# A change to a kernel

A Trainium2 kernel in raw Bass. Each change is traced through the code before it is run; then its result is given, and at the end why.

## The inputs

The reference program's inputs, by name, type and shape:

~~~text
x: float32 [2708, 512]
adj: float32 [2708, 2708]
L0_gnn_W: float32 [512, 512]
L0_gnn_b: float32 [512]
L1_gnn_W_Q: float32 [512, 512]
L1_gnn_W_K: float32 [512, 512]
L1_gnn_W_V: float32 [512, 512]
L2_gnn_Wq: float32 [512, 512]
L2_gnn_bq: float32 [512]
L2_gnn_Wk: float32 [512, 512]
L2_gnn_bk: float32 [512]
L2_gnn_Wv: float32 [512, 512]
L2_gnn_bv: float32 [512]
L3_gnn_W: float32 [512, 512]
L3_gnn_b: float32 [512]
~~~

## The kernel

This version passes the check below. Parts that the changes do not touch are left out, as marked.

~~~python
from contextlib import ExitStack
import concourse.bass as bass
from concourse import mybir
F32 = mybir.dt.float32
F16 = mybir.dt.float16
BF16 = mybir.dt.bfloat16
I32 = mybir.dt.int32
ACT = mybir.ActivationFunctionType
ALU = mybir.AluOpType
AX = mybir.AxisListType
RMAX = bass.bass_isa.ReduceOp.max
P = 128
N = 2708
D = 512
KD = D // P
TILES = -(-N // P)
NP = TILES * P
TAIL = N - (TILES - 1) * P
CHUNKS = -(-N // 512)
# ... lines 20 to 25 stand in the diff
DEG_EPS = 1e-8
RSQRT_D = float(D) ** -0.5
FIRST, LAST = 2, TILES - 2
def width(c):
    return min(512, N - 512 * c)
def blocks(g):
    return range(4 * g, min(4 * g + 4, TILES))
def at_least(engine, semaphore, value):
    if not isinstance(value, int) or value > 0:
        engine.wait_ge(semaphore, value)
def over_tiles(engine, body, first=0, end=TILES):
    for t in range(first, FIRST):
        body(t, t % 2)
    with engine.Fori(FIRST, LAST - 1, 2) as t:
        body(t, 0)
        body(t + 1, 1)
# ... lines 42 to 49 stand in the diff
    with ctx:
        def sb(name, shape, dt=F32):
            return ctx.enter_context(nc.sbuf_tensor(name, shape, dt))
        def sem(name):
            return ctx.enter_context(nc.semaphore(name))
        xrow = sb("xrow", [P, TILES, D])
        xT = sb("xT", [P, 2, KD, NP], F16)
        v16 = sb("v16", [P, 2, TILES, D], F16)
        arow = sb("arow", [P, 2, NP])
# ... lines 59 to 66 stand in the diff
        upd = sb("upd", [P, D])
# ... lines 68 to 74 stand in the diff
        bound = sb("bound", [P, 8])
        scale = sb("scale", [P, 8])
        inv = sb("inv", [P, 8])
# ... lines 78 to 81 left out
        vq = sb("vq", [P, KD + 1])
        deg = sb("deg", [P, TILES])
        rabs = sb("rabs", [P, TILES])
# ... lines 85 to 91 left out
        const = sb("const", [P, 4])
# ... lines 93 to 95 left out
        tiny = sb("tiny", [P, 8])
        st6 = sb("st6", [P, 6])
        mv = sb("mv", [P, 2])
        vareps = sb("vareps", [P, 1])
# ... lines 100 to 114 stand in the diff
        small_in = sem("small_in")
        x_in = sem("x_in")
        a0_in = [sem(f"a0_in{i}") for i in range(2)]
# ... lines 118 to 121 left out
        job_done = sem("job_done")
        job_taken = sem("job_taken")
        bounds_set = sem("bounds_set")
        bounds_all = sem("bounds_all")
# ... lines 126 to 130 left out
        summed_abs = sem("summed_abs")
        summed = sem("summed")
        pow_wanted = sem("pow_wanted")
        pow_done = sem("pow_done")
        phase_done = sem("phase_done")
# ... lines 136 to 141 stand in the diff
                    return sem(f"L{l}_{what}")
                self.x_staged = named("x_staged")
                self.x_turned = named("x_turned")
# ... lines 145 to 155 left out
                self.norm_step = named("norm_step")
                self.var_ready = named("var_ready")
                self.rstd_ready = named("rstd_ready")
# ... lines 159 to 164 stand in the diff
                    self.scores_ready = named("scores_ready")
                    self.scores_taken = named("scores_taken")
# ... lines 167 to 175 left out
            engine.wait_ge(phase_done, 4 * phase)
        def cols3(ap):
# ... lines 178 to 184 stand in the diff
            for i, b in enumerate((b0, bv2, b3)):
                sp.dma_start(bias[:, i, :], b.partition_broadcast(P)).then_inc(small_in, 16)
            sp.wait_ge(pads_zero, 3)
            sp.dma_start(xrow[:, 0:TILES - 1, :],
                         x[0:N - TAIL, :].rearrange("(t p) n -> p t n", p=P)).then_inc(x_in, 16)
            sp.dma_start(xrow[0:TAIL, TILES - 1, :], x[N - TAIL:N, :]).then_inc(x_in, 16)
            for t in range(2):
                sp.dma_start(arow[:, t, 0:N], adj[t * P:(t + 1) * P, :]).then_inc(a0_in[t], 16)
            def first_row(t):
                return t * P if isinstance(t, int) else sp.snap(t * P)
            def first_pass(t, s):
                row0 = first_row(t)
                at_least(sp, summed_abs, t - 1)
                at_least(sp, summed, t - 1)
                if isinstance(t, int) and t == TILES - 1:
# ... lines 200 to 210 stand in the diff
                    rows = TAIL if isinstance(t, int) and t == TILES - 1 else P
                    row0 = first_row(t)
                    for h, (c0, c1) in enumerate(((0, 512 * HALF), (512 * HALF, N))):
                        if isinstance(t, int) and t < 2:
                            if l == 0:
                                sp.wait_ge(summed_abs, TILES - 1 + t)
                                sp.wait_ge(summed, TILES - 1 + t)
                            else:
                                sp.wait_ge(L[l - 1].group_turned, CHUNKS * (TILES - 2 + t) + (HALF, CHUNKS)[h])
                            if l == 1:
                                sp.wait_ge(L[0].counted, TILES - 1 + t)
                        else:
                            if l == 0:
                                sp.wait_ge(me.group_lo, (t - 1) * CHUNKS)
                            else:
                                sp.wait_ge(me.group_turned, (t - 2) * CHUNKS + (HALF, CHUNKS)[h])
                        sp.dma_start(arow[0:rows, s, c0:c1], adj[bass.ds(row0, rows), c0:c1])\
                            .then_inc(me.a_in[s][h], 16)
                def store(t):
                    rows = TAIL if isinstance(t, int) and t == TILES - 1 else P
                    row0 = first_row(t)
                    sp.wait_ge(L[3].row_done, t + 1)
                    if isinstance(t, int):
                        sp.dma_start(out[t * P:t * P + rows, :], xrow[0:rows, t, :]).then_inc(out_stored, 16)
                    else:
                        sp.dma_start(out[bass.ds(row0, P), :],
                                     xrow[:, bass.ds(t, 1), :].rearrange("p a n -> p (a n)"))\
# ... lines 238 to 240 left out
                if l < 3:
                    sp.wait_ge(phase_done, 4 * (2 + 2 * l))
                    sp.dma_start(w16[:, :, :, :].rearrange("p h k n -> p (h k n)"), split_dram[V0 + l + 1])\
                        .then_inc(w16_in[l + 1], 16)
# ... lines 245 to 252 stand in the diff
                    with sp.Fori(4, LAST - 1, 2) as t:
                        for j in range(2):
                            load(t + j, j)
                            store(t + (j - 4))
                    for t in range(LAST, TILES):
                        load(t, t % 2)
                    for t in range(LAST - 4, TILES):
                        store(t)
            sp.wait_ge(out_stored, 16 * TILES)
        @block.gpsimd
        def _(pool):
            nc.gpsimd.memset(ident[:, :], 0.0).then_inc(ident_zero, 1)
            pool.wait_ge(ident_zero, 1)
            nc.gpsimd.affine_select(out=ident[:, :], in_=ident[:, :], compare_op=ALU.not_equal, fill=1.0,
                                    base=0, pattern=[[-1, P]], channel_multiplier=1).then_inc(ident_set, 1)
# ... lines 268 to 274 stand in the diff
            pool.wait_ge(bounds_set, 2)
            nc.gpsimd.partition_all_reduce(bound0[:, :], amax0[:, :], P, RMAX).then_inc(bounds_all, 1)
            end_phase(pool, 1)
            for l in LAYERS:
                def stage(t, s):
                    at_least(pool, L[l].x_turned, t - 1)
                    nc.gpsimd.tensor_copy(x_stage[s][:, :], xrow[:, bass.ds(t, 1), :].rearrange("p a n -> p (a n)"))\
                        .then_inc(L[l].x_staged, 1)
                over_tiles(pool, stage)
                end_phase(pool, 2 + 2 * l)
                with pool.Fori(0, TILES) as t:
# ... lines 286 to 290 left out
        def _(pe):
            job = [0]
            def begin_job():
                at_least(pe, job_taken, job[0] - 7)
# ... lines 295 to 297 left out
            def turn_weights(i):
                pe.wait_ge(w_in[i], 16)
                for o in range(KD):
                    b = begin_job()
                    for k in range(KD):
                        last = nc.tensor.transpose(b[:, k * P:(k + 1) * P], slot3(i)[:, k, o * P:(o + 1) * P], ident[:, :])
                    last.then_inc(job_done, 1)
            def product(left, right):
                for i in range(KD):
                    b = begin_job()
                    for k in range(KD):
                        last = nc.tensor.matmul(b[:, :], slot3(left)[:, k, i * P:(i + 1) * P], slot3(right)[:, k, :],
# ... lines 310 to 319 stand in the diff
            pe.wait_ge(small_in, 16 * 5)
            pe.wait_ge(dve_step, 1)
            b = begin_job()
            for k in range(KD):
                last = nc.tensor.matmul(b[:, :], bk_wide[:, k, :], slot3(WQ2)[:, k, :], start=(k == 0), stop=(k == KD - 1))
            last.then_inc(job_done, 1)
            b = begin_job()
            for j in range(KD + 1):
                for k in range(KD):
                    left = slot3(WK2)[:, k, j * P:(j + 1) * P] if j < KD else bk_wide[:, k, :]
                    last = nc.tensor.matmul(b[:, j:j + 1], left, bcol[:, 0, k:k + 1], start=(k == 0), stop=(k == KD - 1))
            last.then_inc(job_done, 1)
            turn_weights(WV2)
            turn_weights(W0)
            end_phase(pe, 1)
            for l in LAYERS:
                me = L[l]
                def turn_x(t, s):
                    at_least(pe, me.xT_lo, t - 1)
                    pe.wait_ge(me.x_staged, t + 1)
                    for k in range(KD):
                        last = nc.tensor.transpose(turn_bank[s][:, k * P:(k + 1) * P],
                                                   x_stage[s][:, k * P:(k + 1) * P], ident[:, :])
                    last.then_inc(me.x_turned, 1)
                def project(t, s):
                    if not (isinstance(t, int) and t == TILES - 1):
                        turn_x(t + 1, 1 - s)
                    pe.wait_ge(me.xT_lo, t + 1)
                    at_least(pe, me.v_lo, t - 1)
                    n = 0
                    for xh, wh in ((0, 0), (0, 1), (1, 0)):
                        for k in range(KD):
                            last = nc.tensor.matmul(out_bank[s][:, :], xT[:, xh, k, bass.ds(t * P, P)],
                                                    w16[:, wh, k, :], start=(n == 0), stop=(n == 3 * KD - 1))
                            n += 1
                    last.then_inc(me.v_ready, 1)
                def turn_group(t, s, g):
                    G = t * CHUNKS + g
                    at_least(pe, me.group_lo, G - 1)
# ... lines 359 to 364 left out
                    for n, k in enumerate(blocks(g)):
                        last = nc.tensor.transpose(b[:, n * P:(n + 1) * P], arow[:, s, k * P:(k + 1) * P], ident[:, :])
                    last.then_inc(me.group_turned, 1)
                def use_group(t, s, g):
                    G = t * CHUNKS + g
                    r = (2 * s + g) % RING
                    if g == 0:
                        at_least(pe, me.out_taken, t - 1)
                    pe.wait_ge(me.group_lo, G + 1)
                    for n, k in enumerate(blocks(g)):
                        for ph, vh in ((0, 0), (0, 1), (1, 0)):
# ... lines 376 to 391 stand in the diff
                    at_least(pe, me.scores_taken, t * CHUNKS + c - 2)
                    n, w = 0, width(c)
                    for qh, xh in ((0, 0), (0, 1), (1, 0)):
                        for k in range(KD):
                            last = nc.tensor.matmul(score_bank[c % 3][:, 0:w], qT[:, s, qh, k, :],
                                                    xT[:, xh, k, 512 * c:512 * c + w], start=(n == 0), stop=(n == 3 * KD - 1))
                            n += 1
                    last.then_inc(me.scores_ready, 1)
                def rows(t, s):
                    last_tile = isinstance(t, int) and t == TILES - 1
                    if is_attention[l]:
                        for c in range(CHUNKS):
                            if not last_tile:
# ... lines 405 to 412 stand in the diff
                        if g + 1 < CHUNKS:
                            turn_group(t, s, g + 1)
# ... lines 415 to 418 left out
                    pe.wait_ge(w16_in[l], 16)
                turn_x(0, 0)
# ... lines 421 to 429 stand in the diff
                    turn_group(0, 0, 0)
                over_tiles(pe, rows)
                end_phase(pe, 3 + 2 * l)
        @block.scalar
        def _(act):
            job = [0]
            def take_job(dst, factor=1.0):
                act.wait_ge(job_done, job[0] + 1)
# ... lines 438 to 477 stand in the diff
                                         ACT.Copy, scale=factor).then_inc(me.v_hi, 1)
                def group_hi(t, s, g):
# ... lines 480 to 482 left out
                    at_least(act, me.group_used, G - RING + 1)
                    w = P * len(blocks(g))
                    nc.scalar.activation(pT[:, r, 0, 0:w], turn_bank[g % 2][:, 0:w], ACT.Copy,
                                         scale=2.0 ** P_BITS if is_attention[l] else scale0[:, 1:2])\
                        .then_inc(me.group_hi, 1)
                def query_hi(t, s):
                    act.wait_ge(me.q_ready, t + 1)
                    at_least(act, me.scores_ready, (t - 1) * CHUNKS)
                    for j in range(KD):
                        if l == 2:
# ... lines 493 to 500 stand in the diff
                    nc.scalar.activation(arow[:, s, 0:N], arow[:, s, 0:N], ACT.Exp, bias=negmax[:, s:s + 1],
                                         scale=const[:, 0:1], accum_out=rowsum[:, s:s + 1]).then_inc(me.probs_ready, 1)
# ... lines 503 to 518 stand in the diff
        @block.vector
        def _(dve):
            steps = [0]
            def step(ins):
                ins.then_inc(dve_step, 1)
                steps[0] += 1
                dve.wait_ge(dve_step, steps[0])
            def powers(bound_, scale_, inv_, tops):
                w = len(tops)
                step(nc.vector.tensor_scalar(inv_[:, 0:w], bound_[:, 0:w], 2.0 ** -100, 2.0 ** 100, ALU.max, ALU.min))
                step(nc.vector.tensor_scalar(inv_[:, 0:w].bitcast(I32), inv_[:, 0:w].bitcast(I32), EXP_MASK, None,
                                             ALU.bitwise_and))
                step(nc.vector.reciprocal(scale_[:, 0:w], inv_[:, 0:w]))
                for i, top in enumerate(tops):
                    if top:
                        nc.vector.tensor_scalar(scale_[:, i:i + 1], scale_[:, i:i + 1], 2.0 ** top, None, ALU.mult)
                        step(nc.vector.tensor_scalar(inv_[:, i:i + 1], inv_[:, i:i + 1], 2.0 ** -top, None, ALU.mult))
            dve.wait_ge(small_in, 16 * 5)
            dve.wait_ge(constants_set, 2)
            for k in range(KD):
                last = nc.vector.tensor_scalar(bk_wide[:, k, :], ones[:, :], bcol[:, 1, k:k + 1], None, ALU.mult)
            step(last)
# ... lines 541 to 575 stand in the diff
            step(nc.vector.tensor_reduce(amax0[:, 1:2], rabs[:, :], AX.X, ALU.max))
            dve.wait_ge(pow_done, 1)
            nc.vector.tensor_reduce(amax0[:, 0:1], dis[:, :], AX.X, ALU.max).then_inc(bounds_set, 1)
            dve.wait_ge(bounds_all, 2)
            powers(bound0, scale0, inv0, [0, W_TOP, W_TOP])
            step(nc.vector.tensor_scalar(kz[:, :], dis[:, :], scale0[:, 0:1], 2.0 ** -25, ALU.mult, ALU.mult))
            step(nc.vector.tensor_scalar(kout[:, :], dis[:, :], inv0[:, 0:1], inv0[:, 1:2], ALU.mult, ALU.mult))
            step(nc.vector.tensor_scalar(kout[:, :], kout[:, :], inv0[:, 2:3], inv[:, V0:V0 + 1], ALU.mult, ALU.mult))
            step(nc.vector.tensor_scalar(kout[:, :], kout[:, :], 2.0 ** 25, None, ALU.mult))
            end_phase(dve, 1)
            for l in LAYERS:
                me = L[l]
                x_factor = scale0[:, 2:3] if l == 0 else 2.0 ** X_BITS
# ... lines 589 to 596 stand in the diff
                    step(nc.vector.reciprocal(invdeg[:, :], tmp[:, :]))
# ... lines 598 to 608 stand in the diff
                                                   ALU.mult, ALU.subtract).then_inc(me.v_lo, 1)
                def group_lo(t, s, g):
# ... lines 611 to 614 left out
                    nc.vector.scalar_tensor_tensor(pT[:, r, 1, 0:w], turn_bank[g % 2][:, 0:w],
                                                   2.0 ** P_BITS if is_attention[l] else scale0[:, 1:2],
                                                   pT[:, r, 0, 0:w], ALU.mult, ALU.subtract).then_inc(me.group_lo, 1)
                def query_lo(t, s):
                    dve.wait_ge(me.q_hi, t + 1)
                    if l == 2:
                        for j in range(KD):
                            last = nc.vector.tensor_scalar(upd[:, j * P:(j + 1) * P], q_bank[:, j * P:(j + 1) * P], V_SHIFT,
                                                           vq[:, j:j + 1], ALU.mult, ALU.add)
                        last.then_inc(me.q_step, 1)
                        dve.wait_ge(me.q_step, t + 1)
# ... lines 626 to 633 stand in the diff
                        dve.wait_ge(me.a_in[s][c // HALF], (t - s) * 8 + 16)
                    dve.wait_ge(me.scores_ready, t * CHUNKS + c + 1)
                    a = arow[:, s, 512 * c:512 * c + width(c)]
                    b = score_bank[c % 3][:, 0:width(c)]
                    if l == 1:
                        nc.vector.tensor_tensor(a, b, a, ALU.mult).then_inc(me.scores_taken, 1)
                    else:
                        nc.vector.scalar_tensor_tensor(a, a, const[:, 1:2], b, ALU.mult, ALU.add)\
                            .then_inc(me.scores_taken, 1)
                def chunk_max(t, s, c):
                    dve.wait_ge(me.scores_taken, t * CHUNKS + c + 1)
                    nc.vector.tensor_reduce(cmax[:, s, c:c + 1], arow[:, s, 512 * c:512 * c + width(c)], AX.X, ALU.max)\
                        .then_inc(me.max_step, 1)
                def row_max(t, s):
                    n = t * TILE_STEPS + CHUNKS
                    dve.wait_ge(me.max_step, n)
                    top = tiny[:, 1:2]
                    nc.vector.tensor_reduce(top, cmax[:, s, :], AX.X, ALU.max).then_inc(me.max_step, 1)
                    dve.wait_ge(me.max_step, n + 1)
                    if l == 1:
                        nc.vector.tensor_scalar(negmax[:, s:s + 1], top, const[:, 0:1], -1.0, ALU.mult, ALU.mult)\
                            .then_inc(me.rowmax_ready, 1)
                        return
                    r, r_all, logit_max = tiny[:, 2:3], tiny[:, 3:4], tiny[:, 4:5]
                    nc.vector.scalar_tensor_tensor(junk[:, 0:D], row(xrow, t), 1.0, ubk[:, :], ALU.mult, ALU.mult,
                                                   accum_out=r).then_inc(me.max_step, 1)
                    dve.wait_ge(me.max_step, n + 2)
                    nc.vector.tensor_tensor(r_all, r, vq[:, KD:KD + 1], ALU.add).then_inc(me.max_step, 1)
                    dve.wait_ge(me.max_step, n + 3)
                    nc.vector.tensor_scalar(logit_max, top, const[:, 0:1], r_all, ALU.mult, ALU.add)\
# ... lines 664 to 668 left out
                def update(t, s):
# ... lines 670 to 676 left out
                    if is_attention[l]:
# ... lines 678 to 683 left out
                        if l == 2:
                            norm_step(nc.vector.tensor_tensor(y[:, :], y[:, :], bias[:, 1, :], ALU.add))
                    elif l == 0:
                        nc.vector.scalar_tensor_tensor(y[:, :], acc, kout[:, bass.ds(t, 1)], row(xrow, t), ALU.mult, ALU.add)\
                            .then_inc(me.out_taken, 1)
                        dve.wait_ge(me.out_taken, t + 1)
                        norm_step(nc.vector.tensor_tensor(y[:, :], y[:, :], bias[:, 0, :], ALU.add))
                    else:
                        norm_step(nc.vector.tensor_tensor(upd[:, :], row(v16[:, 0], t), row(v16[:, 1], t), ALU.add))
                        norm_step(nc.vector.scalar_tensor_tensor(upd[:, :], upd[:, :], kself[:, bass.ds(t, 1)], bias[:, 2, :],
                                                                 ALU.mult, ALU.add))
                        nc.vector.scalar_tensor_tensor(upd[:, :], acc, kout[:, bass.ds(t, 1)], upd[:, :], ALU.mult, ALU.add)\
                            .then_inc(me.out_taken, 1)
                        dve.wait_ge(me.out_taken, t + 1)
                        norm_step(nc.vector.scalar_tensor_tensor(y[:, :], upd[:, :], 0.0, row(xrow, t), ALU.max, ALU.add))
# ... lines 699 to 701 left out
                    nc.vector.tensor_scalar(vareps[:, :], mv[:, 1:2], LN_EPS, None, ALU.add).then_inc(me.var_ready, 1)
                def normalise(t):
                    dve.wait_ge(me.rstd_ready, t + 1)
                    nc.vector.tensor_scalar(row(xrow, t), y[:, :], mv[:, 0:1], rstd[:, 0:1], ALU.subtract, ALU.mult)\
                        .then_inc(me.row_done, 1)
                def rows(t, s):
                    first = isinstance(t, int) and t == 0
                    last_tile = isinstance(t, int) and t == TILES - 1
                    if is_attention[l]:
# ... lines 711 to 718 stand in the diff
                                update(t - 1, 1 - s)
                            if c == 3 and not first:
# ... lines 721 to 729 left out
                    for g in range(CHUNKS):
                        group_lo(t, s, g)
                        if g == 1 and not first:
                            update(t - 1, 1 - s)
                        if g == 3 and not first:
                            normalise(t - 1)
# ... lines 736 to 748 stand in the diff
                    row_max(0, 0)
                over_tiles(dve, rows)
# ... lines 751 to 755 left out
def kernel(**inputs):
# ... lines 757 to 762 left out
    for name in _INS:
        a = _np.ascontiguousarray(inputs[name])
        arrays[f"in_{name}"] = a
        args.append(nc.dram_tensor(f"in_{name}", a.shape, _mybir.dt.from_np(a.dtype), kind="ExternalInput").ap())
    args.append(nc.dram_tensor("out_x", (N, D), F32, kind="ExternalOutput").ap())
# ... lines 768 to 770 left out
~~~

## The check

Each version is built for the chip and then run in the instruction-level simulator with its race detector on. The run must end, and the outputs must be finite and agree with the reference within bounds. A version can fail by a data race, a semaphore race, a deadlock, NaN or inf, wrong values, a read of memory that it has not written, or a refusal by the build. The simulator fills memory that was never written with NaN and refuses most reads of bytes that still belong to an earlier tile.

## Change 1, to the kernel above

~~~diff
--- before.py
+++ after.py
@@ -20,6 +20,7 @@
 RING = 4
 HALF = 3
 X_BITS, W_TOP, M_TOP, P_BITS = 10, 14, 13, 14
+Q1_SHIFT = 2.0 ** -24
 V_SHIFT = 2.0 ** -(9 + X_BITS)
 EXP_MASK = 0x7F800000
 LN_EPS = 1e-5
@@ -42,8 +43,8 @@
     for t in range(LAST, end):
         body(t, t % 2)
 def graph_layers(nc, x, adj, w0, b0, wq1, wk1, wv1, wq2, bq2, wk2, bk2, wv2, bv2, w3, b3, out):
-    split_dram = nc.dram_tensor("split_weights", [6, P, 2 * KD * D], F16, kind="Internal").ap()
-    V0, V1, V2, V3, M1, M2 = range(6)
+    split_dram = nc.dram_tensor("split_weights", [7, P, 2 * KD * D], F16, kind="Internal").ap()
+    V0, V1, V2, V3, Q1, K1, M2 = range(7)
     LAYERS = range(4)
     is_attention = [False, True, True, False]
     ctx = ExitStack()
@@ -59,8 +60,9 @@
         pT = sb("pT", [P, RING, 2, 512], F16)
         qT = sb("qT", [P, 2, 2, KD, P], F16)
         w16 = sb("w16", [P, 2, KD, D], F16)
-        m16 = sb("m16", [P, 2, KD, D], F16)
-        junk = sb("junk", [P, N], BF16)
+        m16 = sb("m16", [P, 2, 2, KD, D], F16)
+        junk = m16[:, 1, :, :, :].rearrange("p h k n -> p (h k n)").bitcast(BF16)[:, 0:N]
+        q1T = sb("q1T", [P, 2, KD, P], F16)
         bias = sb("bias", [P, 3, D])
         ubk = sb("ubk", [P, D])
         y = sb("y", [P, D])
@@ -68,7 +70,7 @@
         x_stage = [y, upd]
         ident = sb("ident", [P, P])
         bcol = sb("bcol", [P, 2, KD])
-        bk_wide = sb("bk_wide", [P, KD, P])
+        bk_wide = pT[:, 0, :, :].rearrange("p h n -> p (h n)").bitcast(F32).rearrange("p (k n) -> p k n", k=KD)
         ones = sb("ones", [P, P])
         mhalf = sb("mhalf", [P, TILES])
         amax = sb("amax", [P, 8])
@@ -100,15 +102,18 @@
         rstd = sb("rstd", [P, 1])
         whole = [xT[:, :, :, :].rearrange("p h k n -> p (h k n)").bitcast(F32),
                  v16[:, :, :, :].rearrange("p h t n -> p (h t n)").bitcast(F32),
-                 m16[:, :, :, :].rearrange("p h k n -> p (h k n)").bitcast(F32)]
+                 m16[:, 0, :, :, :].rearrange("p h k n -> p (h k n)").bitcast(F32)]
+        SPLIT_ORDER = (K1, M2, Q1, V1, V2, V3, V0)
+        TILES_AHEAD = 5
+        TILES_UNROLLED = TILES_AHEAD + len(SPLIT_ORDER)
         def slot(i):
             at = KD * D * (i % 5)
             return whole[i // 5][:, at:at + KD * D]
         def slot3(i):
             return slot(i).rearrange("p (k n) -> p k n", k=KD)
-        WQ1, WK1, WQ1T, WK1T, WQ2, WK2, W0, W0T, WV1, WV2, W3 = range(11)
-        M1_SLOT, M2_SLOT, WV2T = WQ1, WK1, WQ1T
-        final = [W0T, WV1, WV2T, W3, M1_SLOT, M2_SLOT]
+        WQ1, WK1, WV2T, WK1T, WQ2, WK2, W0, W0T, WV1, WV2, W3 = range(11)
+        M2_SLOT = WK1
+        final = [W0T, WV1, WV2T, W3, WQ1, WK1T, M2_SLOT]
         bank = [ctx.enter_context(nc.psum_tensor(f"bank{i}", [P, 512], F32)) for i in range(8)]
         score_bank, turn_bank, out_bank, q_bank = bank[0:3], bank[3:5], bank[5:7], bank[7]
         w_in = [sem(f"w_in{i}") for i in range(11)]
@@ -136,6 +141,7 @@
         out_stored = sem("out_stored")
         w16_in = [None] + [sem(f"L{l}_w16_in") for l in (1, 2, 3)]
         m16_in = [None] + [sem(f"L{l}_m16_in") for l in (1, 2)]
+        parts_in_m16 = [None, (Q1, K1), (M2,)]
         class Layer:
             def __init__(self, l):
                 def named(what):
@@ -159,6 +165,9 @@
                 self.row_done = named("row_done")
                 if is_attention[l]:
                     self.q_ready = named("q_ready")
+                    self.q1_ready = named("q1_ready")
+                    self.q1_hi = named("q1_hi")
+                    self.q1_lo = named("q1_lo")
                     self.q_hi = named("q_hi")
                     self.q_lo = named("q_lo")
                     self.q_step = named("q_step")
@@ -178,7 +187,7 @@
             return ap.rearrange("p (k n) -> p k n", k=KD)
         @block.sync
         def _(sp):
-            for i, w in ((WQ1, wq1), (WK1, wk1), (WQ2, wq2), (WK2, wk2), (WV2, wv2), (W0, w0), (WV1, wv1), (W3, w3)):
+            for i, w in ((WK1, wk1), (WQ2, wq2), (WK2, wk2), (WV2, wv2), (W0, w0), (WQ1, wq1), (WV1, wv1), (W3, w3)):
                 sp.dma_start(slot3(i), w.rearrange("(k p) n -> p k n", p=P)).then_inc(w_in[i], 16)
             sp.dma_start(bcol[:, 0, :], bq2.rearrange("(k p) -> p k", p=P), allow_slow_non_contiguous=True).then_inc(small_in, 16)
             sp.dma_start(bcol[:, 1, :], bk2.rearrange("(k p) -> p k", p=P), allow_slow_non_contiguous=True).then_inc(small_in, 16)
@@ -200,11 +209,18 @@
                     sp.dma_start(arow[0:TAIL, s, 0:N], adj[N - TAIL:N, :]).then_inc(a0_in[s], 16)
                 else:
                     sp.dma_start(arow[:, s, 0:N], adj[bass.ds(row0, P), :]).then_inc(a0_in[s], 16)
-            for n, which in enumerate((M1, M2, V1, V2, V3)):
+            for t in range(2, TILES_AHEAD):
+                first_pass(t, t % 2)
+            for n, which in enumerate(SPLIT_ORDER[:-1]):
+                first_pass(TILES_AHEAD + n, (TILES_AHEAD + n) % 2)
                 sp.wait_ge(split_lo, n + 1)
                 sp.dma_start(split_dram[which], w16[:, :, :, :].rearrange("p h k n -> p (h k n)"))\
                     .then_inc(split_stored, 16)
-            over_tiles(sp, first_pass, first=FIRST)
+            with sp.Fori(TILES_UNROLLED, LAST - 1, 2) as t:
+                first_pass(t, 0)
+                first_pass(t + 1, 1)
+            for t in range(LAST, TILES):
+                first_pass(t, t % 2)
             for l in LAYERS:
                 def load(t, s, l=l):
                     me = L[l]
@@ -245,8 +261,9 @@
                     over_tiles(sp, load, first=FIRST)
                     if is_attention[l + 1]:
                         sp.wait_ge(phase_done, 4 * (3 + 2 * l))
-                        sp.dma_start(m16[:, :, :, :].rearrange("p h k n -> p (h k n)"), split_dram[M1 + l])\
-                            .then_inc(m16_in[l + 1], 16)
+                        for i, part in enumerate(parts_in_m16[l + 1]):
+                            sp.dma_start(m16[:, i, :, :, :].rearrange("p h k n -> p (h k n)"), split_dram[part])\
+                                .then_inc(m16_in[l + 1], 16)
                 else:
                     for t in range(2, 4):
                         load(t, t % 2)
@@ -268,7 +285,7 @@
             nc.gpsimd.memset(mhalf[:, :], -0.5).then_inc(constants_set, 1)
             nc.gpsimd.memset(ones[:, :], 1.0).then_inc(constants_set, 1)
             pool.wait_ge(bounds_set, 1)
-            nc.gpsimd.partition_all_reduce(bound[:, 0:7], amax[:, 0:7], P, RMAX).then_inc(bounds_all, 1)
+            nc.gpsimd.partition_all_reduce(bound[:, :], amax[:, :], P, RMAX).then_inc(bounds_all, 1)
             pool.wait_ge(constants_set, 1)
             pool.wait_ge(pow_wanted, 1)
             nc.gpsimd.tensor_tensor(dis[:, :], tmp[:, :], mhalf[:, :], ALU.pow).then_inc(pow_done, 1)
@@ -310,10 +327,7 @@
                                                 start=(k == 0), stop=(k == KD - 1))
                     last.then_inc(job_done, 1)
             pe.wait_ge(ident_set, 1)
-            turn_weights(WQ1)
             turn_weights(WK1)
-            pe.wait_ge(job_taken, 8)
-            product(WQ1T, WK1T)
             pe.wait_ge(w_in[WQ2], 16)
             pe.wait_ge(w_in[WK2], 16)
             product(WQ2, WK2)
@@ -376,16 +390,25 @@
                             last = nc.tensor.matmul(out_bank[s][:, :], pT[:, r, ph, n * P:(n + 1) * P], v16[:, vh, k, :],
                                                     start=(k == 0 and ph + vh == 0), stop=(k == TILES - 1 and ph == 1))
                     last.then_inc(me.group_used, 1)
-                def query(t, s):
-                    at_least(pe, me.q_lo, t)
+                def weigh(part, right):
                     for j in range(KD):
                         n = 0
                         for mh, xh in ((0, 0), (0, 1), (1, 0)):
                             for k in range(KD):
-                                last = nc.tensor.matmul(q_bank[:, j * P:(j + 1) * P], m16[:, mh, k, j * P:(j + 1) * P],
-                                                        xT[:, xh, k, bass.ds(t * P, P)], start=(n == 0), stop=(n == 3 * KD - 1))
+                                last = nc.tensor.matmul(q_bank[:, j * P:(j + 1) * P], m16[:, part, mh, k, j * P:(j + 1) * P],
+                                                        right(xh, k), start=(n == 0), stop=(n == 3 * KD - 1))
                                 n += 1
-                    last.then_inc(me.q_ready, 1)
+                    return last
+                def first_query(t):
+                    at_least(pe, me.q_lo, t)
+                    weigh(0, lambda xh, k: xT[:, xh, k, bass.ds(t * P, P)]).then_inc(me.q1_ready, 1)
+                def query(t, s):
+                    if l == 1:
+                        pe.wait_ge(me.q1_lo, t + 1)
+                        weigh(1, lambda xh, k: q1T[:, xh, k, :]).then_inc(me.q_ready, 1)
+                    else:
+                        at_least(pe, me.q_lo, t)
+                        weigh(0, lambda xh, k: xT[:, xh, k, bass.ds(t * P, P)]).then_inc(me.q_ready, 1)
                 def scores(t, s, c):
                     if c == 0:
                         pe.wait_ge(me.q_lo, t + 1)
@@ -405,8 +428,11 @@
                                 if c == CHUNKS - 1:
                                     turn_group(t, s, 0)
                                 scores(t + 1, 1 - s, c)
-                                if c == 2 and not (isinstance(t, int) and t >= LAST):
-                                    query(t + 2, s)
+                                if not (isinstance(t, int) and t >= LAST):
+                                    if c == 0 and l == 1:
+                                        first_query(t + 2)
+                                    if c == 2:
+                                        query(t + 2, s)
                         if last_tile:
                             turn_group(t, s, 0)
                     for g in range(CHUNKS):
@@ -421,9 +447,11 @@
                 over_tiles(pe, project)
                 end_phase(pe, 2 + 2 * l)
                 if is_attention[l]:
-                    pe.wait_ge(m16_in[l], 16)
-                    query(0, 0)
-                    query(1, 1)
+                    pe.wait_ge(m16_in[l], 16 * len(parts_in_m16[l]))
+                    for t in range(2):
+                        if l == 1:
+                            first_query(t)
+                        query(t, t)
                     for c in range(CHUNKS):
                         scores(0, 0, c)
                 else:
@@ -438,40 +466,48 @@
                 b = bank[job[0] % 8]
                 job[0] += 1
                 nc.scalar.activation(dst, b[:, 0:dst.shape[-1]], ACT.Copy, scale=factor).then_inc(job_taken, 1)
-            for i in (WQ1T, WK1T):
-                for o in range(KD):
-                    take_job(slot3(i)[:, o, :])
-            for i in (M1_SLOT, M2_SLOT):
-                for o in range(KD):
-                    take_job(slot3(i)[:, o, :], RSQRT_D)
+            for o in range(KD):
+                take_job(slot3(WK1T)[:, o, :])
+            for o in range(KD):
+                take_job(slot3(M2_SLOT)[:, o, :], RSQRT_D)
             take_job(ubk[:, :], RSQRT_D)
             take_job(vq[:, :], RSQRT_D)
             for i in (WV2T, W0T):
                 for o in range(KD):
                     take_job(slot3(i)[:, o, :])
+            def sum_abs(t, s):
+                act.wait_ge(a0_in[s], (t - s) * 8 + 16)
+                at_least(act, summed_abs, t)
+                nc.scalar.activation(junk, arow[:, s, 0:N], ACT.Abs,
+                                     accum_out=rabs[:, t:t + 1] if isinstance(t, int) else rabs[:, bass.ds(t, 1)])\
+                    .then_inc(summed_abs, 1)
+            for t in range(TILES_AHEAD):
+                sum_abs(t, t % 2)
             act.wait_ge(scales_set, 1)
-            for n, which in enumerate((M1, M2, V1, V2, V3, V0)):
+            for n, which in enumerate(SPLIT_ORDER):
+                sum_abs(TILES_AHEAD + n, (TILES_AHEAD + n) % 2)
                 if n:
                     act.wait_ge(split_stored, 16 * n)
-                if which in (V1, V3):
+                if which in (V1, V3, Q1):
                     act.wait_ge(w_in[final[which]], 16)
                 nc.scalar.activation(w16[:, 0, :, :].rearrange("p k n -> p (k n)"), slot(final[which]), ACT.Copy,
                                      scale=scale[:, which:which + 1]).then_inc(split_hi, 1)
-            def sum_abs(t, s):
-                act.wait_ge(a0_in[s], (t - s) * 8 + 16)
-                at_least(act, summed_abs, t)
-                nc.scalar.activation(junk[:, :], arow[:, s, 0:N], ACT.Abs,
-                                     accum_out=rabs[:, t:t + 1] if isinstance(t, int) else rabs[:, bass.ds(t, 1)])\
-                    .then_inc(summed_abs, 1)
-            over_tiles(act, sum_abs)
+            with act.Fori(TILES_UNROLLED, LAST - 1, 2) as t:
+                sum_abs(t, 0)
+                sum_abs(t + 1, 1)
+            for t in range(LAST, TILES):
+                sum_abs(t, t % 2)
             end_phase(act, 1)
             for l in LAYERS:
                 me = L[l]
                 x_factor = scale0[:, 2:3] if l == 0 else 2.0 ** X_BITS
-                def project(t, s):
+                def turned_hi(t, s):
                     act.wait_ge(me.x_turned, t + 1)
                     nc.scalar.activation(xT[:, 0, :, bass.ds(t * P, P)], cols3(turn_bank[s][:, :]), ACT.Copy,
                                          scale=x_factor).then_inc(me.xT_hi, 1)
+                def project(t, s):
+                    if not (isinstance(t, int) and t == TILES - 1):
+                        turned_hi(t + 1, 1 - s)
                     act.wait_ge(me.v_ready, t + 1)
                     factor = kz[:, bass.ds(t, 1)] if l == 0 else V_SHIFT
                     nc.scalar.activation(v16[:, 0, bass.ds(t, 1), :].rearrange("p a n -> p (a n)"), out_bank[s][:, :],
@@ -493,8 +529,13 @@
                             last = nc.scalar.activation(qT[:, s, 0, j, :], q_bank[:, j * P:(j + 1) * P], ACT.Identity,
                                                         scale=V_SHIFT, bias=vq[:, j:j + 1])
                         elif j == 0:
-                            last = nc.scalar.activation(qT[:, s, 0, :, :], cols3(q_bank[:, :]), ACT.Copy, scale=V_SHIFT)
+                            last = nc.scalar.activation(qT[:, s, 0, :, :], cols3(q_bank[:, :]), ACT.Copy, scale=Q1_SHIFT)
                     last.then_inc(me.q_hi, 1)
+                def first_query_hi(t):
+                    act.wait_ge(me.q1_ready, t + 1)
+                    at_least(act, me.q_ready, t)
+                    nc.scalar.activation(q1T[:, 0, :, :], cols3(q_bank[:, :]), ACT.Copy, scale=V_SHIFT)\
+                        .then_inc(me.q1_hi, 1)
                 def exps(t, s):
                     act.wait_ge(me.rowmax_ready, t + 1)
                     at_least(act, me.out_taken, t - 1)
@@ -503,16 +544,21 @@
                 def rows(t, s):
                     last_tile = isinstance(t, int) and t == TILES - 1
                     if is_attention[l] and not (isinstance(t, int) and t >= LAST):
+                        if l == 1:
+                            first_query_hi(t + 2)
                         query_hi(t + 2, s)
                     for g in range(CHUNKS):
                         group_hi(t, s, g)
                     if is_attention[l] and not last_tile:
                         exps(t + 1, 1 - s)
+                turned_hi(0, 0)
                 over_tiles(act, project)
                 end_phase(act, 2 + 2 * l)
                 if is_attention[l]:
-                    query_hi(0, 0)
-                    query_hi(1, 1)
+                    for t in range(2):
+                        if l == 1:
+                            first_query_hi(t)
+                        query_hi(t, t)
                     exps(0, 0)
                 over_tiles(act, rows)
                 end_phase(act, 3 + 2 * l)
@@ -541,35 +587,46 @@
             nc.vector.memset(xrow[:, TILES - 1, :], 0.0).then_inc(pads_zero, 1)
             for s in range(2):
                 nc.vector.memset(arow[:, s, N:NP], 0.0).then_inc(pads_zero, 1)
-            for i, w in ((V0, W0), (V1, WV1), (V2, WV2), (V3, W3)):
+            def sum_row(t, s):
+                dve.wait_ge(a0_in[s], (t - s) * 8 + 16)
+                nc.vector.tensor_reduce(deg[:, t:t + 1] if isinstance(t, int) else deg[:, bass.ds(t, 1)],
+                                        arow[:, s, 0:N], AX.X, ALU.add).then_inc(summed, 1)
+            def largest(i, numbers):
+                return nc.vector.tensor_reduce(amax[:, i:i + 1], numbers, AX.X, ALU.max, apply_absolute_value=True)
+            for i, w in ((K1, WK1), (V2, WV2), (V0, W0), (Q1, WQ1), (V1, WV1), (V3, W3)):
                 dve.wait_ge(w_in[w], 16)
-                nc.vector.tensor_reduce(amax[:, i:i + 1], slot(w), AX.X, ALU.max, apply_absolute_value=True)
-            for i, n in ((M1, 12), (M2, 16)):
-                dve.wait_ge(job_taken, n)
-                nc.vector.tensor_reduce(amax[:, i:i + 1], slot(final[i]), AX.X, ALU.max, apply_absolute_value=True)
-            dve.wait_ge(job_taken, 18)
-            step(nc.vector.tensor_reduce(amax[:, 6:7], vq[:, 0:KD], AX.X, ALU.max, apply_absolute_value=True))
-            nc.vector.tensor_scalar(amax[:, 6:7], amax[:, 6:7], 2.0 ** -9, None, ALU.mult).then_inc(bounds_set, 1)
+                largest(i, slot(w))
+                if i == K1:
+                    step(nc.vector.memset(tiny[:, 0:1], 0.0))
+            for t in range(TILES_AHEAD - 2):
+                sum_row(t, t % 2)
+            dve.wait_ge(job_taken, 10)
+            largest(M2, slot(M2_SLOT))
+            step(largest(7, vq[:, 0:KD]))
+            nc.vector.tensor_scalar(amax[:, 7:8], amax[:, 7:8], 2.0 ** -9, None, ALU.mult).then_inc(bounds_set, 1)
+            for t in range(TILES_AHEAD - 2, TILES_AHEAD):
+                sum_row(t, t % 2)
             dve.wait_ge(bounds_all, 1)
-            step(nc.vector.tensor_tensor(bound[:, M2:M2 + 1], bound[:, M2:M2 + 1], bound[:, 6:7], ALU.max))
-            powers(bound, scale, inv, [W_TOP] * 4 + [M_TOP] * 2)
+            step(nc.vector.tensor_tensor(bound[:, M2:M2 + 1], bound[:, M2:M2 + 1], bound[:, 7:8], ALU.max))
+            powers(bound, scale, inv, [W_TOP] * 6 + [M_TOP])
             nc.vector.tensor_scalar(vq[:, 0:KD], vq[:, 0:KD], scale[:, M2:M2 + 1], 2.0 ** -9, ALU.mult, ALU.mult)\
                 .then_inc(scales_set, 1)
-            dve.wait_ge(job_taken, 26)
-            for n, which in enumerate((M1, M2, V1, V2, V3, V0)):
+            dve.wait_ge(job_taken, 18)
+            for n, which in enumerate(SPLIT_ORDER):
+                sum_row(TILES_AHEAD + n, (TILES_AHEAD + n) % 2)
                 dve.wait_ge(split_hi, n + 1)
                 nc.vector.scalar_tensor_tensor(w16[:, 1, :, :].rearrange("p k n -> p (k n)"), slot(final[which]),
                                                scale[:, which:which + 1],
                                                w16[:, 0, :, :].rearrange("p k n -> p (k n)"),
                                                ALU.mult, ALU.subtract).then_inc(split_lo, 1)
+            with dve.Fori(TILES_UNROLLED, LAST - 1, 2) as t:
+                sum_row(t, 0)
+                sum_row(t + 1, 1)
             dve.wait_ge(x_in, 32)
             nc.vector.tensor_reduce(amax0[:, 2:3], xrow[:, :, :].rearrange("p t n -> p (t n)"), AX.X, ALU.max,
                                     apply_absolute_value=True)
-            def sum_row(t, s):
-                dve.wait_ge(a0_in[s], (t - s) * 8 + 16)
-                nc.vector.tensor_reduce(deg[:, t:t + 1] if isinstance(t, int) else deg[:, bass.ds(t, 1)],
-                                        arow[:, s, 0:N], AX.X, ALU.add).then_inc(summed, 1)
-            over_tiles(dve, sum_row)
+            for t in range(LAST, TILES):
+                sum_row(t, t % 2)
             dve.wait_ge(summed, TILES)
             nc.vector.tensor_scalar(tmp[:, :], deg[:, :], DEG_EPS, None, ALU.add).then_inc(pow_wanted, 1)
             dve.wait_ge(summed_abs, TILES)
@@ -589,8 +646,12 @@
                 def row(buf, t):
                     return buf[:, t, :] if isinstance(t, int) else buf[:, bass.ds(t, 1), :].rearrange("p a n -> p (a n)")
                 if is_attention[l]:
-                    step(nc.vector.tensor_scalar(const[:, 0:1], inv[:, M1 + l - 1:M1 + l], 0.5, None, ALU.mult))
-                    step(nc.vector.tensor_scalar(const[:, 1:2], scale[:, M1 + l - 1:M1 + l], 4.0, None, ALU.mult))
+                    if l == 1:
+                        step(nc.vector.tensor_scalar(const[:, 0:1], inv[:, Q1:Q1 + 1], inv[:, K1:K1 + 1], None, ALU.mult))
+                        step(nc.vector.tensor_scalar(const[:, 0:1], const[:, 0:1], RSQRT_D * 2.0 ** 23, None, ALU.mult))
+                    else:
+                        step(nc.vector.tensor_scalar(const[:, 0:1], inv[:, M2:M2 + 1], 0.5, None, ALU.mult))
+                        step(nc.vector.tensor_scalar(const[:, 1:2], scale[:, M2:M2 + 1], 4.0, None, ALU.mult))
                     step(nc.vector.tensor_scalar(const[:, 2:3], inv[:, V0 + l:V0 + l + 1], 2.0 ** (9 - P_BITS), None, ALU.mult))
                 if l == 3:
                     step(nc.vector.tensor_scalar(tmp[:, :], count[:, :], 1.0, None, ALU.max))
@@ -598,11 +659,14 @@
                     step(nc.vector.tensor_scalar(const[:, 0:1], inv[:, V3:V3 + 1], 2.0 ** 9, None, ALU.mult))
                     step(nc.vector.tensor_scalar(kout[:, :], invdeg[:, :], inv0[:, 1:2], const[:, 0:1], ALU.mult, ALU.mult))
                     step(nc.vector.tensor_scalar(kself[:, :], invdeg[:, :], 1.0, const[:, 0:1], ALU.add, ALU.mult))
-                def project(t, s):
+                def turned_lo(t, s):
                     dve.wait_ge(me.xT_hi, t + 1)
                     nc.vector.scalar_tensor_tensor(xT[:, 1, :, bass.ds(t * P, P)], cols3(turn_bank[s][:, :]), x_factor,
                                                    xT[:, 0, :, bass.ds(t * P, P)], ALU.mult, ALU.subtract)\
                         .then_inc(me.xT_lo, 1)
+                def project(t, s):
+                    if not (isinstance(t, int) and t == TILES - 1):
+                        turned_lo(t + 1, 1 - s)
                     dve.wait_ge(me.v_hi, t + 1)
                     factor = kz[:, bass.ds(t, 1)] if l == 0 else V_SHIFT
                     nc.vector.scalar_tensor_tensor(row(v16[:, 1], t), out_bank[s][:, :], factor, row(v16[:, 0], t),
@@ -626,8 +690,12 @@
                         nc.vector.tensor_tensor(qT[:, s, 1, :, :], cols3(upd[:, :]), qT[:, s, 0, :, :],
                                                 ALU.subtract).then_inc(me.q_lo, 1)
                     else:
-                        nc.vector.scalar_tensor_tensor(qT[:, s, 1, :, :], cols3(q_bank[:, :]), V_SHIFT, qT[:, s, 0, :, :],
+                        nc.vector.scalar_tensor_tensor(qT[:, s, 1, :, :], cols3(q_bank[:, :]), Q1_SHIFT, qT[:, s, 0, :, :],
                                                        ALU.mult, ALU.subtract).then_inc(me.q_lo, 1)
+                def first_query_lo(t):
+                    dve.wait_ge(me.q1_hi, t + 1)
+                    nc.vector.scalar_tensor_tensor(q1T[:, 1, :, :], cols3(q_bank[:, :]), V_SHIFT, q1T[:, 0, :, :],
+                                                   ALU.mult, ALU.subtract).then_inc(me.q1_lo, 1)
                 TILE_STEPS = CHUNKS + (4 if l == 2 else 1)
                 def scores_taken(t, s, c):
                     if c in (0, HALF):
@@ -711,8 +779,11 @@
                         for c in range(CHUNKS):
                             if not last_tile:
                                 scores_taken(t + 1, 1 - s, c)
-                                if c == 2 and not (isinstance(t, int) and t >= LAST):
-                                    query_lo(t + 2, s)
+                                if not (isinstance(t, int) and t >= LAST):
+                                    if c == 0 and l == 1:
+                                        first_query_lo(t + 2)
+                                    if c == 2:
+                                        query_lo(t + 2, s)
                                 if c:
                                     chunk_max(t + 1, 1 - s, c - 1)
                             if c == 0 and not first:
@@ -736,13 +807,16 @@
                         if l == 0 and g == 4:
                             for h in range(2):
                                 dve.wait_ge(me.a_in[s][h], (t - s) * 8 + 16)
-                            nc.vector.tensor_scalar(junk[:, :], arow[:, s, 0:N], 0.0, None, ALU.not_equal, ALU.add,
+                            nc.vector.tensor_scalar(junk, arow[:, s, 0:N], 0.0, None, ALU.not_equal, ALU.add,
                                                     accum_out=count[:, bass.ds(t, 1)]).then_inc(me.counted, 1)
+                turned_lo(0, 0)
                 over_tiles(dve, project)
                 end_phase(dve, 2 + 2 * l)
                 if is_attention[l]:
-                    query_lo(0, 0)
-                    query_lo(1, 1)
+                    for t in range(2):
+                        if l == 1:
+                            first_query_lo(t)
+                        query_lo(t, t)
                     for c in range(CHUNKS):
                         scores_taken(0, 0, c)
                         chunk_max(0, 0, c)
~~~

### Trace

1. Inventory, in diff order.
   - Adds `Q1_SHIFT`. `split_dram` grows to 7 parts.
   - `m16` gains a part dimension, `junk` becomes a view of `m16[:, 1]`, `q1T` is new, and `bk_wide` becomes a view of `pT[:, 0]`.
   - `whole[2]` is `m16[:, 0]`. There is a new slot map, `SPLIT_ORDER` (7 parts), `TILES_AHEAD = 5`, `TILES_UNROLLED = 12`.
   - Adds semaphores `q1_ready/hi/lo`.
   - SP: new weight order, first-pass loads mixed with split stores, two loads into `m16`.
   - Pool: the reduce takes all 8 columns.
   - PE: the WQ1 transpose and first product are gone. `weigh` and `first_query` are new.
   - ACT: fewer jobs, `sum_abs` mixed with the splits, `turned_hi` one tile ahead, `first_query_hi`.
   - DVE: `largest`, `sum_row` mixed in, new constants, `turned_lo`, `first_query_lo`.

2. Sizes. N = 2708 gives TILES = 22, TAIL = 20, CHUNKS = 6, LAST = 20. A slot is 2048 fp32. `xT` holds 2·4·2816/2 = 11264 fp32 and `v16` also 11264, so five slots (10240) fit each. `m16[:, 0]` is 4096 fp16 = 2048 fp32, exactly slot 10. `m16[:, 1]` is 4096 two-byte elements, at least 2708 for `junk`. `pT[:, 0]` is 1024 fp16 = 512 fp32 = KD·P for `bk_wide`. All shapes agree.

3. Does an alias collide in time? `bk_wide` is written and read in phase 1, and `pT` is first written by `group_hi` in a later phase. `junk` is written by `sum_abs` and by the layer 0 count, and the K1 load into `m16[:, 1]` waits `phase_done` 12. In layer 2 `row_max` writes `junk[:, 0:D]`, while that layer reads only part 0. Layer 1 `row_max` returns before `junk`. These close.

4. `q_bank` and `q1T` in layer 1, tile t. `first_query(t)` waits `q_lo` t, so the previous readers of the bank are done. `first_query_hi` waits `q1_ready` t+1 and `q_ready` t, so `query(t-1)` has finished reading `q1T`. `first_query_lo` waits `q1_hi` t+1, and `query` waits `q1_lo` t+1 before it rewrites the bank. ACT and DVE never read the bank together, since `query_lo` waits `q_hi`. For tile 0 the `at_least` waits vanish and nothing precedes them. The Trainium skill's PSUM page makes bank × quadrant the unit of collision, and these waits keep the engines apart there.

5. Does the extra query stage form a cycle in `rows(t)`? PE issues `scores(t+1, 0)`, then `first_query(t+2)`, which needs `q_lo` t+2, given by `query_lo(t+1)` in trip t-1. ACT begins with `first_query_hi(t+2)`. DVE takes score 0, then `first_query_lo(t+2)`. PE reaches `query(t+2)` after `scores(t+1, 2)`, which needs only scores of tile t and earlier to be taken. No cycle.

6. Projection ahead. PE `turn_x(t+1)` waits `xT_lo` t. ACT starts with `turned_hi(0)`, then in trip 0 waits `x_turned` 2, which PE gives before it waits `xT_lo` 1. DVE gives `xT_lo` 1 from `turned_lo(0)`. In a middle trip t = 8, ACT waits `x_turned` 10 while PE needs `xT_lo` 8, and `x_staged` 10, for which Pool waits `x_turned` 8. Trip 20 turns tile 21, and trip 21 turns nothing. It closes.

7. Layer 1 scaling. The `m16_in` wait is 32, which is two loads of 16. `const[:, 0:1]` is inv Q1 · inv K1 · RSQRT_D · 2^23. The product carries X_BITS twice (2^20) and 2^-19 · 2^-24 from the shifts, so 2^-23 is left to undo. The constant fits.

8. Slot reuse in phase 1. `M2_SLOT = WK1`, slot 1, in `xT`. PE reads it in `turn_weights(WK1)`, jobs 1 to 4. ACT writes it in `take_job(slot3(M2_SLOT)[:, o, :], RSQRT_D)`, for jobs 5 to 8. DVE now also reads it: the first entry of the new loop is `(K1, WK1)`, which runs `largest(i, slot(w))` over all of slot 1. The earlier code never took a maximum of raw WK1.

9. What orders that DVE read before the ACT write? ACT waits only `job_done` 5 to 8. PE raises those after `ident_set`, `w_in[WK1]`, `w_in[WQ2]`, `w_in[WK2]` and its reads of slot 1, all printed. PE's `pe.wait_ge(dve_step, 1)` stands after `product(WQ2, WK2)`, and step 1 is the `bk_wide` step, before the maximum. DVE does publish a step after `largest` for K1, through `step(nc.vector.memset(tiny[:, 0:1], 0.0))`, making `dve_step` 2. Neither PE nor ACT waits for 2 before the writes. `begin_job` throttles PE on `job_taken`, an ACT count. The Pool semaphore on this path does not follow the DVE read.

10. Could timing hide it? DVE first waits `small_in` 80, whose DMAs SP issues after all eight weight loads, then makes `bk_wide` and the memsets. PE needs only the first three weights. ACT can therefore overwrite slot 1 before DVE reads it, giving K1 a bound taken from M2. No wait orders the pair in either direction.

11. Other slots. WV2T is slot 2 and WK1T slot 3, which no DMA loads. W0T is slot 7. The DVE maxima of V2 and V0 read slots 9 and 6, which no job writes. `largest(M2, ...)` waits `job_taken` 10. Only slot 1 conflicts.

12. First pass counts. SP issues tiles 0 and 1, then 2 to 4, then `TILES_AHEAD + n` over `SPLIT_ORDER[:-1]`, six trips: 5 to 10. Its `Fori` begins at 12. ACT and DVE walk all seven parts, tiles 5 to 11. Who loads tile 11? For it ACT waits `a0_in[1]` at (11-1)·8+16 = 96, while tiles 1, 3, 5, 7, 9 give 80. SP loads tile 12, then `first_pass(13)` waits `summed_abs` 12, and that count stops at 11. This is a second fault, a hang later in phase 1.

13. Ranking. Both faults are present on every schedule. The unordered pair on slot 1 is met among the weight jobs, before `scales_set`, `split_lo` and tile 11. A detector that checks accesses as they run should report the ACT write against the DVE read of `slot(WK1)` first. If the pair escaped it, the stop at tile 11 would be the outcome. The forecast is a data race, with the hang as the alternative.

Verdict before the run: it fails with a data race (chance of passing: 2 in 100).

### Result

The version failed with a data race.

~~~text
RaceCondition: Single-core race (core 0)
READ(xT) without proper synchronization with prior op WRITE(xT) which is Activation instruction #5, but this READ is only synchronized with Activation instructions through #0.
Prior Instruction I-6434 : ACT Activation wait:S[job_done]>=5 out=[dt.float32@xT_set+2048:[[11264, 128], [1, 512]]] in=[dt.float32@bank4_set:[[512, 128], [1, 512]], 0, 0.04419417382415922, 0] func=ActivationFunctionType.Copy  update:S[job_taken]++1
Current Instruction I-7556 : DVE TensorReduce wait:S[w_in1]>=16 out=[dt.float32@amax_set+5:[[8, 128], [1, 1]]] in=[dt.float32@xT_set+2048:[[11264, 128], [1, 2048]]] op=AluOpType.max axis=AxisListType.X apply_absolute_value=True 
~~~

## Trying a fix

Steps 8 to 10 found this: I-6434 is the ACT job write of M2 behind `job_done` 5, at xT+2048, slot 1; I-7556 is the DVE maximum of WK1, column 5. PE must wait `dve_step` 2 before `product(WQ2, WK2)`. Step 12's missing tile 11 load is mended too.

~~~diff
--- before.py
+++ after.py
@@ -217,4 +217,5 @@
                 sp.dma_start(split_dram[which], w16[:, :, :, :].rearrange("p h k n -> p (h k n)"))\
                     .then_inc(split_stored, 16)
+            first_pass(TILES_UNROLLED - 1, (TILES_UNROLLED - 1) % 2)
             with sp.Fori(TILES_UNROLLED, LAST - 1, 2) as t:
                 first_pass(t, 0)
@@ -331,4 +332,5 @@
             pe.wait_ge(w_in[WQ2], 16)
             pe.wait_ge(w_in[WK2], 16)
+            pe.wait_ge(dve_step, 2)
             product(WQ2, WK2)
             pe.wait_ge(small_in, 16 * 5)
~~~

Step 2 follows the K1 maximum, so `job_done` 5 and ACT's write now follow that read. DVE reaches step 2 on `small_in`, `constants_set` and `w_in[WK1]` alone, so no cycle appears. Tile 11 becomes the sixth load of `a0_in[1]`, giving 96, and its waits ask only for counts of 10, reached before the last split. The remaining risk is an unseen fault in the later layers, none of which has run yet. Chance of passing: 84 in 100.

The patched version passed the check.

The pass confirms that the two hunks together satisfy the check; neither was tested alone, and the patched version was not run on a chip. The wait cures the race. "PE must wait" is too strong: ACT could wait `dve_step` 2 before the `M2_SLOT` jobs. The patch gives up the product's overlap with `small_in` and DVE's first steps, and leaves `pe.wait_ge(dve_step, 1)` redundant. The change itself stays whole.

## Why change 1 failed

The rule is the message's: a read and another engine's write of the same bytes need a wait, direct or through other engines, that orders them. The run met the write first; the code needs the read of `WK1` first, so the wait belongs ahead of the write. The Trainium skill's overview likewise says that engines are ordered only by semaphores and that unsynchronised access is a real hazard. Before the change DVE read slot 1 only as `M2_SLOT`, after `job_taken` 16.

The second fault's rule is that a wait needs a load to supply its count: tile 11 had consumers and no load.

On a chip the result could be wrong: the K1 bound can mix `WK1` with the product of `WQ2` and `WK2`. A wrong bound partly cancels through `inv`; a bound too small could overflow fp16. The size of the error was not measured.

The trace in hindsight. Steps 8 to 10 decided it, and the message confirms the missing order.

The second fault in step 12 recounts correctly: five odd tiles give 80 against a wait of 96, and `first_pass(13)` needs `summed_abs` 12 while the count stops at 11. The failing run ended before that point, and both faults were mended in one try, so the hang was never run. The patched version does not have it: `first_pass(TILES_UNROLLED - 1, (TILES_UNROLLED - 1) % 2)` loads tile 11.

To carry over. When a change adds a read of a weight slot that a later product reuses under another name, check that a wait orders the read against that overwrite; the load's semaphore alone does not. When a loop is partly unrolled with one list shortened by an element, count the trips on every engine.
